# A change to a kernel

A Trainium2 kernel in raw Bass. Each change is traced through the code before it is run; then its result is given, and at the end why.

## The inputs

From the reference program:

~~~python
kernel_name = 'mk_prb_d1_jaxref_r4_5b2987'
~~~

The reference program's inputs, by name, type and shape:

~~~text
L0_attn_hidden_states: float32 [1, 2048, 1024]
L0_attn_in_proj_w: float32 [10304, 1024]
L0_attn_conv_weight: float32 [6144, 4]
L0_attn_conv_bias: float32 [6144]
L0_attn_dt_bias: float32 [64]
L0_attn_A_log: float32 [64]
L0_attn_D: float32 [64]
L0_attn_norm_weight: float32 [4096]
L0_attn_out_proj_w: float32 [1024, 4096]
L0_ffn_W_base: float32 [1024, 1024]
L0_ffn_b_base: float32 [1024]
L0_ffn_W_router: float32 [8, 1024]
L0_ffn_b_router: float32 [8]
L0_ffn_lora_A: float32 [8, 1024, 16]
L0_ffn_lora_B: float32 [8, 16, 1024]
~~~

## The kernel

This version passes the check below. Parts that the changes do not touch are left out, as marked.

~~~python
from contextlib import ExitStack
import concourse.bass as bass
from concourse import mybir
F32 = mybir.dt.float32
F16 = mybir.dt.float16
BF16 = mybir.dt.bfloat16
I32 = mybir.dt.int32
ALU = mybir.AluOpType
ACT = mybir.ActivationFunctionType
AX = mybir.AxisListType
P = 128
L = 2048
DM = 1024
KT = DM // P
H, HD, NS, G = 64, 64, 128, 8
HG = H // G
GC = HG * HD
XT = GC // P
TAPS = 4
NCT = XT + 2
NU = NCT + 4
ST = 512
NC = ST // P
CHUNKS = L // P
HALF = L // 2
STEPS = 2 * G
E, R = 8, 16
ER = E * R
AUX = H + E + ER
EPS = 1e-5
SCALE = 64.0
LN_POW = -0.5
OUT_POW2 = SCALE ** 4
A_DT, A_W, A_ELA, A_ETOT, A_NLA = range(5)
REC_D = 5 * NC * HG
REC_NW = REC_D + HG
REC_LA = REC_NW + XT
PARTS = 3
LAW = 32
REC = REC_LA + NC * LAW // 2
C_ID, C_LE, C_GT, C_NEG, C_HOT, C_K = 0, P, 2 * P, 3 * P, 4 * P, 4 * P + HG * P
CST = C_K + E
CW = NCT * (TAPS + 1)
def at_least(engine, sem, value):
    if isinstance(value, int) and value <= 0:
        return
    engine.wait_ge(sem, value)
def prologue(nc, ext, d, keep):
    xn, Wb, ident32, stage = keep["xn"], keep["W"], keep["ident32"], keep["stage"]
    ORDER = [2, 3, 0, 1]
    rows = [T * NC + c for T in ORDER for c in range(NC)]
    NF = KT + 3
    ring = lambda n: (n + SHIFT - NF) % RING
    order = [KT, KT + 1] + list(range(KT)) + [KT + 2]
    FIRST_SLOTS = NU + XT - NF
    TAKE, LOAD = 5, 3
    with ExitStack() as ctx:
        def sb(name, shape, dt=F32):
            return ctx.enter_context(nc.sbuf_tensor("p_" + name, shape, dt))
        def sem(name):
            return ctx.enter_context(nc.semaphore("p_" + name))
# ... lines 62 to 70 left out
        cst = sb("cst", [P, CST])
# ... lines 72 to 89 left out
        la = sb("la", [P, CHUNKS, H])
# ... lines 91 to 93 left out
        ps = [ctx.enter_context(nc.psum_tensor(f"p_ps{i}", [P, 512], F32)) for i in range(8)]
        PT, PA, PB, PH, PD = ps[0:2], ps[2], ps[3:5], ps[5], ps[6:8]
        s_cst = sem("cst")
# ... lines 97 to 107 left out
        s_dec, s_ddec, s_pdec = sem("dec"), sem("ddec"), sem("pdec")
        block = ctx.enter_context(nc.Block())
        NCST = 8
        @block.sync
        def _(sp):
            def x_row(i):
                sp.dma_start(xrow[:, i % 3, :], ext["x"][rows[i] * P:(rows[i] + 1) * P, :]).then_inc(s_x[i % 3], 16)
# ... lines 115 to 158 left out
        def wview(q, h):
            return Wb[:, FIRST_SLOTS + q, h, 0:4 * AUX if KT <= q < KT + 2 else DM]
        @block.scalar
        def _(act):
            act.wait_ge(s_cst, 16 * NCST)
            nc.scalar.activation(expa[:], alog[:], ACT.Exp).then_inc(s_pdec, 1)
            def split(n):
                q = order[n]
                act.wait_ge(s_w[ring(n)], 16 * (n // RING + 1))
                w = wview(q, 0)
                nc.scalar.activation(w, stage[:, ring(n), 0:w.shape[1]], ACT.Copy, scale=SCALE).then_inc(s_whi, 1)
            for i in range(CHUNKS):
                T, c = i // NC, i % NC
# ... lines 172 to 182 left out
                if i:
                    act.wait_ge(s_hw, i)
                nc.scalar.activation(aux[:], PA[:, 0:AUX], ACT.Copy, scale=1.0 / SCALE).then_inc(s_auxs, 1)
                if i == 0:
                    for n in range(2, NF):
                        split(n)
                if i == TAKE:
                    for q in range(FIRST_SLOTS):
                        b = (q + SHIFT) % RING
                        act.wait_ge(keep["stage_full"][b], 16)
                        nc.scalar.activation(Wb[:, q, 0, :], stage[:, b, :], ACT.Copy, scale=SCALE).then_inc(keep["w_high"], 1)
                act.wait_ge(s_ht, i + 1)
                if i:
                    act.wait_ge(s_base, 2 * i)
                nc.scalar.activation(hwT[:, 0, :], PH[:, 0:P], ACT.Copy).then_inc(s_hh, 1)
            act.wait_ge(s_ddec, 1)
            nc.scalar.activation(tmp[:], tmp[:], ACT.Exp).then_inc(s_pdec, 1)
            act.wait_ge(s_pdec, 2)
            nc.scalar.activation(tmp[:], tmp[:], ACT.Ln, bias=onesf[:, 0:1]).then_inc(s_pdec, 1)
            for n, arr in enumerate((A_ELA, A_W, A_ETOT)):
                for b in range(2):
# ... lines 204 to 211 left out
        def _(pool):
            nc.gpsimd.memset(mhalf[:], LN_POW).then_inc(s_init, 1)
            pool.wait_ge(s_init, 4)
            for i in range(CHUNKS):
                pool.wait_ge(s_ve, i + 1)
                nc.gpsimd.tensor_tensor(rstd[:], veps[:], mhalf[:], ALU.pow).then_inc(s_rs, 1)
        @block.vector
        def _(dve):
            chain = [0]
            s_c = keep["s_chain"]
            def link(ins):
                chain[0] += 1
                ins.then_inc(s_c, 1)
                dve.wait_ge(s_c, chain[0])
            nc.vector.memset(zst[:], 0.0).then_inc(s_init, 1)
            nc.vector.memset(keep["halo"][:], 0.0).then_inc(s_init, 1)
            link(nc.vector.memset(onesf[:], 1.0))
            dve.wait_ge(s_cst, 16 * NCST)
            nc.vector.tensor_copy(ident32[:], cst[:, C_ID:C_ID + P])
            nc.vector.tensor_copy(keep["ident16"][:], cst[:, C_ID:C_ID + P])
            nc.vector.tensor_copy(keep["identb"][:], cst[:, C_ID:C_ID + P])
            nc.vector.tensor_copy(keep["neg"][:], cst[:, C_NEG:C_NEG + P])
            nc.vector.memset(rec[:, :, REC_LA:REC], 0.0)
            link(nc.vector.tensor_copy(keep["hot"][:], cst[:, C_HOT:C_HOT + HG * P]))
            nc.vector.tensor_scalar(nwall[:], nwall[:], SCALE, None, ALU.mult).then_inc(s_init, 1)
            def split(n):
                q = order[n]
                dve.wait_ge(s_whi, n + 1)
                hi, lo = wview(q, 0), wview(q, 1)
                nc.vector.scalar_tensor_tensor(lo, stage[:, ring(n), 0:lo.shape[1]], SCALE, hi,
                                               op0=ALU.mult, op1=ALU.subtract).then_inc(s_wlo, 1)
            def norm(i):
                dve.wait_ge(s_x[i % 3], 16 * (i // 3 + 1))
# ... lines 245 to 247 left out
                if i:
                    dve.wait_ge(s_rs, i)
                nc.vector.tensor_scalar(veps[:], mv[:, 1:2], EPS, None, ALU.add).then_inc(s_ve, 1)
                dve.wait_ge(s_rs, i + 1)
                if i >= 2:
                    dve.wait_ge(s_tr, 2 * (i - 1))
                nc.vector.tensor_scalar(xnrow[:, i % 2, :], xrow[:, i % 3, :], mv[:, 0:1], rstd[:, 0:1],
                                        ALU.subtract, ALU.mult).then_inc(s_xnr, 1)
            def low(i):
                T, c = i // NC, i % NC
                for b in range(2):
                    dve.wait_ge(s_hi, 2 * i + b + 1)
                    hl = xn[:, T % 2, 4 * b:4 * b + 4, :, c * P:(c + 1) * P]
                    nc.vector.tensor_tensor(hl[:, :, 1, :], PT[b][:].rearrange("p (k t) -> p k t", k=4),
                                            hl[:, :, 0, :], ALU.subtract).then_inc(s_lo, 1)
# ... lines 263 to 267 left out
            for i in range(CHUNKS):
# ... lines 269 to 289 left out
                nc.vector.tensor_tensor(hw[:].rearrange("p (e r) -> p e r", r=R),
                                        aux[:, H + E:AUX].rearrange("p (e r) -> p e r", r=R),
                                        gate[:].unsqueeze(2).to_broadcast([P, E, R]), ALU.mult).then_inc(s_hw, 1)
                if i >= 2:
                    dve.wait_ge(s_o[i % 2], 16 * (i // 2))
# ... lines 295 to 304 left out
                if i == TAKE:
                    for q in range(FIRST_SLOTS):
                        dve.wait_ge(keep["w_high"], q + 1)
                        nc.vector.scalar_tensor_tensor(Wb[:, q, 1, :], stage[:, (q + SHIFT) % RING, :], SCALE, Wb[:, q, 0, :],
                                                       op0=ALU.mult, op1=ALU.subtract).then_inc(keep["w_split"], 1)
                dve.wait_ge(s_xb, i + 1)
                for b in range(2):
# ... lines 312 to 314 left out
                last.then_inc(s_or, 1)
            nc.vector.scalar_tensor_tensor(tmp[:], dtraw[:], -1.0, dtraw[:], op0=ALU.mult, op1=ALU.min).then_inc(s_ddec, 1)
            dve.wait_ge(s_pdec, 3)
            link(nc.vector.scalar_tensor_tensor(dtraw[:], dtraw[:], 0.0, tmp[:], op0=ALU.max, op1=ALU.add))
            nc.vector.scalar_tensor_tensor(a_t[:], dtraw[:], -1.0, expa[:].unsqueeze(1).to_broadcast([P, CHUNKS, H]),
                                           op0=ALU.mult, op1=ALU.mult).then_inc(s_ddec, 1)
            def rec4(src, o, w, neg=None):
                dst = rec[:, :, o:o + NC * HG].rearrange("p (f g s) (c h) -> p f s g c h", f=2, s=2, h=HG)
                s4 = src.rearrange("p (f s c) (g h) -> p f s g c h", f=2, s=2, h=HG)
                for f in range(2):
                    for s in range(2):
                        nc.vector.tensor_scalar(dst[:, f, s], s4[:, f, s], w, None, ALU.mult)
            rec4(dtraw[:], A_DT * NC * HG, 1.0)
# ... lines 328 to 333 left out
            for b in range(2):
                dve.wait_ge(s_hi, 2 * CHUNKS + b + 1)
                dve.wait_ge(s_tr, 2 * CHUNKS + b + 1)
                link(nc.vector.tensor_copy(la[:].rearrange("p c h -> p (c h)")[:, b * 512:(b + 1) * 512], PD[b][:]))
                nc.vector.tensor_scalar(la[:, 0, 0:1], la[:, 0, 0:1], 1.0, None, ALU.mult).then_inc(s_ddec, 1)
            dve.wait_ge(s_ddec, 4)
            rec4(la[:], A_NLA * NC * HG, -1.0)
            cur = la
            for n in range(PARTS):
                link(nc.vector.tensor_copy(part[:, n], cur[:]))
                if n + 1 < PARTS:
                    link(nc.vector.tensor_tensor(tmp[:], cur[:], part[:, n], ALU.subtract))
                    cur = tmp
# ... lines 347 to 357 left out
        def _(pe):
            pe.wait_ge(s_init, 4)
            def transposes(i):
                for b in range(2):
                    pe.wait_ge(s_xnr, i + 1)
                    if i:
                        pe.wait_ge(s_lo, 2 * (i - 1) + b + 1)
                    for k in range(4):
                        last = nc.tensor.transpose(PT[b][:, k * P:(k + 1) * P], xnrow[:, i % 2, (4 * b + k) * P:(4 * b + k + 1) * P], ident32[:])
                    last.then_inc(s_tr, 1)
            def three(out, lhs, rhs, first, stop):
                for n, (a, b) in enumerate(((0, 0), (0, 1), (1, 0))):
                    last = nc.tensor.matmul(out, lhs(a), rhs(b), start=first and n == 0, stop=stop and n == 2)
                return last
            transposes(0)
            for i in range(CHUNKS):
                T, c = i // NC, i % NC
                pe.wait_ge(s_lo, 2 * (i + 1))
                def xl(k):
                    return lambda h: xn[:, T % 2, k, h, c * P:(c + 1) * P]
# ... lines 378 to 389 left out
                for b in range(2):
# ... lines 391 to 394 left out
                    if b == 0:
                        pe.wait_ge(s_hw, i + 1)
                        if i:
                            pe.wait_ge(s_hl, i)
                        nc.tensor.transpose(PH[:, 0:P], hw[:], ident32[:]).then_inc(s_ht, 1)
                pe.wait_ge(s_hl, i + 1)
                if i == 0:
                    pe.wait_ge(s_wlo, NF)
                for b in range(2):
                    three(PB[b][:], lambda h: hwT[:, h, :], lambda h: Wb[:, FIRST_SLOTS + KT + 2, h, b * 512:(b + 1) * 512],
                          False, True).then_inc(s_base, 1)
            pe.wait_ge(s_ddec, 2)
            for n, mat in enumerate((cst[:, C_LE:C_LE + P], cst[:, C_GT:C_GT + P], onesf[:])):
                for b in range(2):
# ... lines 409 to 412 left out
                    nc.tensor.matmul(PD[b][:], mat, a_t[:].rearrange("p c h -> p (c h)")[:, b * 512:(b + 1) * 512],
                                     start=True, stop=True).then_inc(s_tr, 1)
OUT_SLOTS = [NU + n for n in range(XT)]
SPLITS = {(0, 0, 1): OUT_SLOTS[:2], (0, 1, 0): OUT_SLOTS[2:], (0, 2, 1): [0, 1], (0, 3, 0): [2, 3],
          (0, 3, 1): [4], (1, 0, 1): [5, 6], (1, 1, 0): [7], (1, 1, 1): [8, 9]}
SILU_MID, SILU_END = {1: [0, 1], 2: [3, 4], 3: [5, 6, 7]}, {1: [2]}
STREAM = [q for key in sorted(SPLITS) for q in SPLITS[key]]
NSTREAM = len(STREAM)
RING = 3
SHIFT = (NSTREAM - NU) % RING
FIRST_USES = [sum((q + SHIFT) % RING == r for q in range(NU)) for r in range(RING)]
STEP_USES = [len(range(r, NSTREAM, RING)) for r in range(RING)]
def loads_into(ring, j, b):
    return FIRST_USES[ring] + j * STEP_USES[ring] + b // RING + 1
def entries_back(b):
    return RING if b >= RING else b + NSTREAM - max(x for x in range(NSTREAM) if x % RING == b)
FILL = (1, 1, 1, 2)
HALVES = sum(FILL)
def units_done(c, place):
    first = c * HALVES + sum(FILL[:place])
    return [h // 2 for h in range(first, first + FILL[place]) if h % 2]
def main_loop(nc, ext, d, keep):
    xn, W, ident32, stage = keep["xn"], keep["W"], keep["ident32"], keep["stage"]
    ident16, identb, neg, hot, cw, halo = (keep[k] for k in ("ident16", "identb", "neg", "hot", "cw", "halo"))
    with ExitStack() as ctx:
        def sb(name, shape, dt=F32):
            return ctx.enter_context(nc.sbuf_tensor("m_" + name, shape, dt))
        def sem(name):
            return ctx.enter_context(nc.semaphore("m_" + name))
        acc = sb("acc", [P, 2, NC, DM])
# ... lines 443 to 451 left out
        dtx = sb("dtx", [P, GC])
        dx16 = sb("dx16", [P, 2, GC], F16)
        wx16 = sb("wx16", [P, 2, GC], F16)
        dec = sb("dec", [P, HG, P])
        g16 = sb("g16", [P, 2, HG, P], F16)
        y = sb("y", [P, GC])
        z16 = sb("z16", [P, 2, GC], F16)
        zT16 = sb("zT16", [P, 2, XT, P], F16)
        bs16 = sb("bs16", [P, 2, P], F16)
        laT = sb("laT", [NC * LAW, 2, P], BF16)
        rec = sb("rec", [P, 2, REC])
        cwg = sb("cwg", [P, CW])
        norms = sb("norms", [P, 7])
        sumsq, var, rstd, mhalf = norms[:, 0:2], norms[:, 2:4], norms[:, 4:6], norms[:, 6:7]
        ps = [ctx.enter_context(nc.psum_tensor(f"m_ps{i}", [P, 512], F32)) for i in range(8)]
        p_proj, p_out, p_x, p_misc, p_dec, p_y, p_v = ps[0:2], ps[2], ps[3], ps[4], ps[5], ps[6], ps[7]
# ... lines 468 to 471 left out
        p_cb = p_misc[:, 2 * P:3 * P]
# ... lines 473 to 476 left out
        acc_stored = [sem("acc_stored0"), sem("acc_stored1")]
        xn_full = [sem("xn_full0"), sem("xn_full1")]
        state_full, state_stored = sem("state_full"), sem("state_stored")
        proj_done, xtr_done, misc_done, dec_done, inter_done, snew_done, intra_done, ztr_done, out_done = (
            sem(n) for n in ("proj_done", "xtr_done", "misc_done", "dec_done", "inter_done", "snew_done",
                             "intra_done", "ztr_done", "out_done"))
        la_tr = sem("la_tr")
        w_high, w_split = keep["w_high"], keep["w_split"]
        proj_evac, silu_done, bc_high, xs_ready, misc_evac, dx_high, exp_done, wx_high, g_high, sq_done, z_high, st_high = (
            sem(n) for n in ("proj_evac", "silu_done", "bc_high", "xs_ready", "misc_evac", "dx_high",
                             "exp_done", "wx_high", "g_high", "sq_done", "z_high", "st_high"))
        la_ready, sg_ready = sem("la_ready"), sem("sg_ready")
        cw_ready, halo_in, conv_step, conv_done, bc_split, dtx_done, dx_split, t_done, ydx_done, wx_split, g_done, g_split, st_scaled, st_done, st_split, y_done, z_done, var_done, z_split, zt_evac, acc_done = (
            sem(n) for n in ("cw_ready", "halo_in", "conv_step", "conv_done", "bc_split", "dtx_done",
                             "dx_split", "t_done", "ydx_done", "wx_split", "g_done", "g_split", "st_scaled",
                             "st_done", "st_split", "y_done", "z_done", "var_done", "z_split", "zt_evac", "acc_done"))
        wx_done, skip_done, rstd_done, mhalf_ready = (sem(n) for n in ("wx_done", "skip_done", "rstd_done", "mhalf_ready"))
        block = ctx.enter_context(nc.Block())
        def record(s, n, c):
            o = (n * NC + c) * HG
            return rec[:, s, o:o + HG]
        def heads(ap):
            return ap.rearrange("p (h q) -> p h q", q=HD)
        def per_head(row):
            return row.unsqueeze(2).to_broadcast([P, HG, HD])
        def splits_before(j, q):
            return NU + j * NSTREAM + STREAM.index(q) + 1
        def steps(engine, body):
            body(0, False)
            with engine.Fori(1, STEPS - 1) as j:
                body(j, False)
            body(STEPS - 1, True)
        @block.sync
        def _(sp):
            def weights(n, src, ring, back):
                at_least(sp, w_split, n - back + 1)
                sp.dma_start(stage[:, ring, :], src).then_inc(stage_full[ring], 16)
            def record_in(s, j):
                if not (isinstance(j, int) and j == 0):
                    at_least(sp, z_split, 8 * j - NC * (1 - s))
                sp.dma_start(rec[:, s, :], d["rec"][:, bass.ds(2 * j + s, 1), :]).then_inc(rec_full[s], 16)
            def state_load(j, g):
                at_least(sp, st_done, 8 * (j - 1) + 1)
                sp.dma_start(state_in[:], d["state"][bass.ds(g, 1), :, :].rearrange("a p c -> p (a c)")).then_inc(state_full, 16)
# ... lines 521 to 529 left out
            def stream(j, g, gnext, lo, hi):
                for b in range(lo, hi):
                    q = STREAM[b]
                    src = (ext["w_out"][bass.ds(g, 1), q - NU] if q >= NU else ext["w_proj"][bass.ds(gnext, 1), q])
                    weights(NU + j * NSTREAM + b, src.rearrange("a p n -> p (a n)"), b % RING,
                            entries_back(b))
# ... lines 536 to 589 left out
        def _(act):
            def split_high(j, n, q, ring, count):
# ... lines 592 to 600 left out
                if q < NU:
                    nc.scalar.activation(w, stage[:, ring, :], ACT.Copy, scale=SCALE).then_inc(w_high, 1)
                else:
                    nw = rec[:, 0, REC_NW + q - NU:REC_NW + q - NU + 1]
                    nc.scalar.activation(w, stage[:, ring, :], ACT.Copy, scale=nw).then_inc(w_high, 1)
            def unit_out(v, q, k):
                act.wait_ge(proj_done, NU * v + q + 1)
                if q < NCT:
                    at_least(act, conv_done, NCT * v + q - 1)
                    nc.scalar.activation(raw[:, q % 2, TAPS - 1:], p_proj[q % 2][:], ACT.Copy,
                                         scale=1.0 / SCALE).then_inc(proj_evac, 1)
                else:
                    at_least(act, z_done, NC * (v - 1) + q - NCT + 1)
                    nc.scalar.activation(sg[:, q - NCT, :], p_proj[q % 2][:], ACT.Copy,
                                         scale=1.0 / SCALE).then_inc(proj_evac, 1)
            def gate_silu(v, q):
                act.wait_ge(proj_evac, NU * v + q + 1)
                nc.scalar.activation(sg[:, q - NCT, :], sg[:, q - NCT, :], ACT.Silu).then_inc(sg_ready, 1)
            def silu(v, vp, q):
                if q >= NCT:
                    gate_silu(v, q)
                    return
                act.wait_ge(conv_done, NCT * v + q + 1)
                if q < XT:
                    if q == 0:
                        at_least(act, xtr_done, NC * (v - 1))
                    nc.scalar.activation(xT[:, vp, q, :], conv[:, q % 2, :], ACT.Silu).then_inc(silu_done, 1)
                else:
                    nc.scalar.activation(conv[:, q % 2, :], conv[:, q % 2, :], ACT.Silu).then_inc(silu_done, 1)
                    act.wait_ge(silu_done, NCT * v + q + 1)
                    if q == XT:
                        at_least(act, inter_done, NC * (v - 1))
                        at_least(act, misc_done, NC * (v - 1))
                    nc.scalar.activation(bc[:, vp, q - XT, 0, :], conv[:, q % 2, :], ACT.Copy).then_inc(bc_high, 1)
            def state_high(k, src):
                at_least(act, inter_done, k)
                nc.scalar.activation(st16[:, 0, :], src, ACT.Copy).then_inc(st_high, 1)
            def decay_exps(k, s, c, b):
                act.wait_ge(dec_done, 2 * k + b + 1)
                if b == 0:
                    at_least(act, g_split, k)
                for h in range(4):
                    i = 4 * b + h
                    last = nc.scalar.activation(dec[:, i, :], p_dec[:, h * P:(h + 1) * P], ACT.Exp,
                                                bias=record(s, A_NLA, c)[:, i:i + 1])
                last.then_inc(exp_done, 1)
            def la_out(v, vp):
                act.wait_ge(la_tr, v + 1)
                at_least(act, dec_done, 2 * NC * (v - 1))
                nc.scalar.activation(laT[:, vp, :], p_la, ACT.Copy).then_inc(la_ready, 1)
            def weights_high(j, s, c, place, last):
                for q in SPLITS.get((s, c, place), []):
                    if q >= NU or not last:
                        b = STREAM.index(q)
                        split_high(j, NU + j * NSTREAM + b, q, b % RING, loads_into(b % RING, j, b))
# ... lines 656 to 672 left out
            def body(j, last):
                for s in range(2):
                    ahead = not (last and s == 1)
                    v = 2 * j + s
                    for c in range(NC):
                        k = 8 * j + NC * s + c
                        units = lambda place: units_done(c, place) if ahead else []
                        silus = lambda which: which.get(c, []) if ahead else []
                        if c == NC - 1 and ahead:
                            la_out(v + 1, 1 - s)
                        act.wait_ge(xtr_done, k + 1)
                        at_least(act, z_split, k)
                        nc.scalar.activation(xs[:], p_x[:], ACT.Copy).then_inc(xs_ready, 1)
                        act.wait_ge(misc_done, k + 1)
                        at_least(act, snew_done, k)
                        nc.scalar.activation(bs16[:], p_bs, ACT.Copy).then_inc(misc_evac, 1)
# ... lines 689 to 697 left out
                        nc.scalar.activation(wx16[:, 0, :], dtx[:], ACT.Copy).then_inc(wx_high, 1)
                        act.wait_ge(g_done, k + 1)
                        at_least(act, intra_done, k)
                        nc.scalar.activation(g16[:, 0], dec[:], ACT.Copy).then_inc(g_high, 1)
                        for q in units(1):
                            unit_out(v + 1, q, k)
# ... lines 704 to 715 left out
                            unit_out(v + 1, q, k)
                        act.wait_ge(y_done, k + 1)
                        at_least(act, ztr_done, k)
                        nc.scalar.activation(z16[:, 1, :], y[:], ACT.Square, accum_out=sumsq[:, c % 2:c % 2 + 1]).then_inc(sq_done, 1)
                        act.wait_ge(z_done, k + 1)
                        nc.scalar.activation(z16[:, 0, :], xs[:], ACT.Copy).then_inc(z_high, 1)
                        weights_high(j, s, c, 1, last)
                        for q in silus(SILU_END):
                            silu(v + 1, (s + 1) % 2, q)
                        if c == NC - 1 and ahead:
                            act.wait_ge(rec_full[1 - s], 16 * (j + 1) if s == 0 else 16 * (j + 2))
                        if c < NC - 1 or ahead:
                            decay_exps(k + 1, s if c < NC - 1 else 1 - s, (c + 1) % NC, 0)
                        for q in units(3):
                            unit_out(v + 1, q, k)
            steps(act, body)
        @block.gpsimd
        def _(pool):
            nc.gpsimd.memset(mhalf, LN_POW).then_inc(mhalf_ready, 1)
            pool.wait_ge(mhalf_ready, 1)
            def body(j, last):
                for s in range(2):
                    for c in range(NC):
# ... lines 739 to 742 left out
                        nc.gpsimd.tensor_tensor(heads(dtx[:]), heads(dtx[:]), per_head(record(s, A_W, c)),
                                                ALU.mult).then_inc(wx_done, 1)
                        nc.gpsimd.tensor_tensor(heads(xs[:]), heads(xs[:]), per_head(rec[:, s, REC_D:REC_D + HG]),
                                                ALU.mult).then_inc(skip_done, 1)
                        pool.wait_ge(var_done, k + 1)
                        at_least(pool, acc_done, 2 * (k - 1))
# ... lines 749 to 752 left out
        def _(dve):
            def split_low(q, ring, n):
                dve.wait_ge(w_high, n + 1)
                sc = SCALE if q < NU else rec[:, 0, REC_NW + q - NU:REC_NW + q - NU + 1]
                nc.vector.scalar_tensor_tensor(W[:, q, 1, :], stage[:, ring, :], sc, W[:, q, 0, :],
                                               op0=ALU.mult, op1=ALU.subtract).then_inc(w_split, 1)
            def weights_low(j, s, c, place, last):
                for q in SPLITS.get((s, c, place), []):
                    if q >= NU or not last:
                        b = STREAM.index(q)
                        split_low(q, b % RING, NU + j * NSTREAM + b)
            def group_constants(j):
                at_least(dve, conv_done, 2 * NCT * j)
                g = j % G
                nc.vector.tensor_copy(cwg[:], cw[:, bass.ds(g * CW, CW)]).then_inc(cw_ready, 1)
                dve.wait_ge(cw_ready, j + 1)
            def convolve(j, s, q):
# ... lines 770 to 780 left out
                nc.vector.tensor_copy(r[:, 0:n], carried).then_inc(halo_in, 1)
                nc.vector.tensor_scalar(a, r[:, n:n + ST], w(n), w(TAPS), ALU.mult, ALU.add).then_inc(conv_step, 1)
                dve.wait_ge(halo_in, NCT * v + q + 1)
                for t in range(n - 1, -1, -1):
# ... lines 785 to 789 left out
            def bc_low(v, vp, q):
                dve.wait_ge(bc_high, 2 * v + q - XT + 1)
                nc.vector.tensor_tensor(bc[:, vp, q - XT, 1, :], conv[:, q % 2, :], bc[:, vp, q - XT, 0, :],
                                        ALU.subtract).then_inc(bc_split, 1)
            def state_low(k, src):
                dve.wait_ge(st_high, k + 1)
                nc.vector.tensor_tensor(st16[:, 1, :], src, st16[:, 0, :], ALU.subtract).then_inc(st_split, 1)
            def zt_out(k):
                dve.wait_ge(ztr_done, k + 1)
                at_least(dve, out_done, 2 * k)
                nc.vector.tensor_copy(zT16[:], p_zT).then_inc(zt_evac, 1)
            def add_out(k, b, s, c):
                dve.wait_ge(out_done, 2 * k + b + 1)
                if b == 0:
                    dve.wait_ge(rstd_done, k + 1)
                o = acc[:, s, c, b * 512:(b + 1) * 512]
                nc.vector.scalar_tensor_tensor(o, p_out[:], rstd[:, c % 2:c % 2 + 1], o, op0=ALU.mult,
                                               op1=ALU.add).then_inc(acc_done, 1)
# ... lines 808 to 817 left out
            def body(j, last):
                for s in range(2):
# ... lines 820 to 822 left out
                    for c in range(NC):
# ... lines 824 to 832 left out
                        nc.vector.tensor_tensor(heads(dtx[:]), heads(xs[:]), per_head(record(s, A_DT, c)),
                                                ALU.mult).then_inc(dtx_done, 1)
                        dve.wait_ge(dx_high, k + 1)
                        nc.vector.tensor_tensor(dx16[:, 1, :], dtx[:], dx16[:, 0, :], ALU.subtract).then_inc(dx_split, 1)
                        dve.wait_ge(inter_done, k + 1)
                        at_least(dve, sq_done, k)
                        nc.vector.tensor_tensor(heads(y[:]), heads(p_v[:]), per_head(record(s, A_ELA, c)),
                                                ALU.mult).then_inc(t_done, 1)
                        if not first:
                            zt_out(k - 1)
                        weights_low(j, s, c, 0, last)
                        dve.wait_ge(exp_done, 2 * k + 2)
                        nc.vector.tensor_tensor(dec[:], dec[:], p_cb.unsqueeze(1).to_broadcast([P, HG, P]),
                                                ALU.mult).then_inc(g_done, 1)
                        dve.wait_ge(wx_high, k + 1)
                        nc.vector.tensor_tensor(wx16[:, 1, :], dtx[:], wx16[:, 0, :], ALU.subtract).then_inc(wx_split, 1)
                        dve.wait_ge(skip_done, k + 1)
                        dve.wait_ge(t_done, k + 1)
                        nc.vector.tensor_tensor(y[:], y[:], xs[:], ALU.add).then_inc(ydx_done, 1)
                        dve.wait_ge(g_high, k + 1)
                        nc.vector.tensor_tensor(g16[:, 1], dec[:], g16[:, 0], ALU.subtract).then_inc(g_split, 1)
                        if not first:
                            if c == 1:
# ... lines 856 to 860 left out
                        nc.vector.tensor_tensor(heads(state[:]), heads(src[:]), per_head(record(s, A_ETOT, c)),
                                                ALU.mult).then_inc(st_scaled, 1)
                        for q in units_done(c - 1, 3) if ahead and c else []:
                            if q < NCT:
# ... lines 865 to 870 left out
                        if not (last and s == 1 and c == NC - 1):
                            dve.wait_ge(st_done, k + 1)
                            state_low(k + 1, state_in[:] if (s == 1 and c == NC - 1) else state[:])
                        dve.wait_ge(intra_done, k + 1)
                        dve.wait_ge(ydx_done, k + 1)
                        nc.vector.tensor_tensor(y[:], y[:], p_y[:], ALU.add).then_inc(y_done, 1)
                        if c == 0:
                            dve.wait_ge(sg_ready, NC * v + 2)
                        elif c == 2:
                            dve.wait_ge(sg_ready, NC * v + NC)
                        dve.wait_ge(y_done, k + 1)
                        nc.vector.scalar_tensor_tensor(xs[:], y[:], SCALE, sg[:, c, :], op0=ALU.mult,
                                                       op1=ALU.mult).then_inc(z_done, 1)
                        dve.wait_ge(sq_done, k + 1)
                        at_least(dve, rstd_done, k - 1)
                        nc.vector.tensor_scalar(var[:, c % 2:c % 2 + 1], sumsq[:, c % 2:c % 2 + 1], OUT_POW2 / GC,
                                                EPS * OUT_POW2, ALU.mult, ALU.add).then_inc(var_done, 1)
                        dve.wait_ge(z_high, k + 1)
                        nc.vector.tensor_tensor(z16[:, 1, :], xs[:], z16[:, 0, :], ALU.subtract).then_inc(z_split, 1)
# ... lines 890 to 900 left out
        def _(pe):
            def three(out, lhs, rhs, first, stop):
                for n, (a, b) in enumerate(((0, 0), (0, 1), (1, 0))):
                    last = nc.tensor.matmul(out, lhs(a), rhs(b), start=first and n == 0, stop=stop and n == 2)
                return last
            def half_unit(v, vp, h, ready):
                q, part = h // 2, h % 2
                out = p_proj[q % 2][:]
                if part == 0:
                    at_least(pe, proj_evac, NU * v + q - 1)
                    at_least(pe, w_split, ready(min(q, NCT) if q < NCT else NU - 1))
                for k in range(4 * part, 4 * part + 4):
                    if q < NCT:
                        last = three(out, lambda x: W[:, q, x, k * P:(k + 1) * P], lambda x: xn[:, vp, k, x, :],
                                     k == 0, k == KT - 1)
                    else:
                        t = (q - NCT) * P
                        last = three(out, lambda x: xn[:, vp, k, x, t:t + P],
                                     lambda x: W[:, NCT + k // 2, x, (k % 2) * 512:(k % 2 + 1) * 512],
                                     k == 0, k == KT - 1)
                if part:
                    last.then_inc(proj_done, 1)
            def out_half(k, b, fresh=None):
                at_least(pe, acc_done, 2 * k + b)
                for i in range(XT):
                    if fresh is not None:
                        pe.wait_ge(w_split, splits_before(fresh, NU + i))
                    last = three(p_out[:], lambda x: zT16[:, x, i, :],
                                 lambda x: W[:, NU + i, x, b * 512:(b + 1) * 512], i == 0, i == XT - 1)
                last.then_inc(out_done, 1)
            def gated_transposes(k):
                pe.wait_ge(z_split, k + 1)
                for x in range(2):
                    for i in range(XT):
                        last = nc.tensor.transpose(p_zT[:, x, i, :], z16[:, x, i * P:(i + 1) * P], ident16[:])
                last.then_inc(ztr_done, 1)
            def la_transpose(v, s, arrived):
                pe.wait_ge(rec_full[s], arrived)
                at_least(pe, g_done, NC * v - 1)
                nc.tensor.transpose(p_la, rec[:, s, REC_LA:REC].bitcast(BF16), identb[:]).then_inc(la_tr, 1)
            def decays(k, v, s, c, b):
                if b == 0 and c == 0:
                    pe.wait_ge(la_ready, v + 1)
                at_least(pe, exp_done, 2 * k + b)
                nc.tensor.matmul(p_dec[:], identb[:], neg[:].unsqueeze(1).to_broadcast([P, 4, P]), start=True, stop=False)
                rows = slice(c * LAW, (c + 1) * LAW)
                for h in range(4):
                    i = 4 * b + h
                    last = nc.tensor.matmul(p_dec[:, h * P:(h + 1) * P], hot[rows, i * P:(i + 1) * P], laT[rows, s, :],
                                            start=False, stop=h == 3)
                last.then_inc(dec_done, 1)
            for h in range(2 * NU):
                half_unit(0, 0, h, lambda q: q + 1)
            la_transpose(0, 0, 16)
            decays(0, 0, 0, 0, 0)
            def body(j, last_step):
                for s in range(2):
# ... lines 958 to 961 left out
                    for c in range(NC):
# ... lines 963 to 965 left out
                        def fill(place, lo=0, hi=9):
                            if ahead:
                                h0 = c * HALVES + sum(FILL[:place])
                                for h in range(h0 + lo, h0 + min(FILL[place], hi)):
                                    if h == 0:
                                        at_least(pe, xn_full[1 - s], 16 * ((j if s == 0 else j + 1) // G))
                                    half_unit(v + 1, 1 - s, h, ready)
                        if c == NC - 1 and ahead:
                            la_transpose(v + 1, 1 - s, 16 * (j + 1) if s == 0 else 16 * (j + 2))
                        if c == 0:
                            pe.wait_ge(silu_done, NCT * v + XT)
                        at_least(pe, zt_evac, k - 1)
                        for i in range(XT):
                            last = nc.tensor.transpose(p_x[:, i * P:(i + 1) * P], xT[:, s, i, t], ident32[:])
                        last.then_inc(xtr_done, 1)
                        if c == 0:
                            pe.wait_ge(bc_split, 2 * (v + 1))
                        if c == NC - 1 and ahead:
                            pe.wait_ge(la_ready, v + 2)
                        elif c == 0:
                            pe.wait_ge(la_ready, v + 1)
                        at_least(pe, g_done, k)
                        for x in range(2):
                            nc.tensor.transpose(p_bs[:, x, :], bc[:, s, 0, x, t], ident16[:])
                        three(p_cb, lambda x: bc[:, s, 0, x, t], lambda x: bc[:, s, 1, x, t], True, True).then_inc(misc_done, 1)
                        fill(0)
                        decays(k, v, s, c, 1)
                        pe.wait_ge(misc_evac, k + 1)
                        pe.wait_ge(st_split, k + 1)
                        at_least(pe, st_done, k)
                        three(p_v[:], lambda x: bc[:, s, 1, x, t], lambda x: st16[:, x, :], True, True).then_inc(inter_done, 1)
                        if not first:
                            pe.wait_ge(xs_ready, k + 1)
# ... lines 999 to 1004 left out
                        pe.wait_ge(wx_split, k + 1)
                        three(p_v[:], lambda x: bs16[:, x, :], lambda x: wx16[:, x, :], True, True).then_inc(snew_done, 1)
                        fill(2)
                        if not first:
                            out_half(k - 1, 1)
                        pe.wait_ge(g_split, k + 1)
                        pe.wait_ge(dx_split, k + 1)
                        at_least(pe, y_done, k)
                        for h in range(HG):
                            o = slice(h * HD, (h + 1) * HD)
                            last = three(p_y[:, o], lambda x: g16[:, x, h, :], lambda x: dx16[:, x, o], True, True)
                        last.then_inc(intra_done, 1)
                        if c < NC - 1:
                            decays(k + 1, v, s, c + 1, 0)
                        elif ahead:
                            decays(k + 1, v + 1, 1 - s, 0, 0)
                        fill(3)
            steps(pe, body)
            gated_transposes(STEPS * 8 - 1)
# ... lines 1024 to 1026 left out
def layer(nc, ext, out):
    d = {
        "xn": nc.dram_tensor("xn_scratch", [2, P, KT * 2 * ST], F16).ap(),
        "rec": nc.dram_tensor("rec_scratch", [P, 2 * STEPS, REC], F32).ap(),
        "state": nc.dram_tensor("state_scratch", [G, P, GC], F32).ap(),
        "part_out": nc.dram_tensor("part_scratch", [L, DM], F32).ap(),
        "out": out,
    }
    with ExitStack() as ctx:
        def sb(name, shape, dt=F32):
            return ctx.enter_context(nc.sbuf_tensor(name, shape, dt))
        keep = {
            "xn": sb("xn_hl", [P, 2, KT, 2, ST], F16),
            "W": sb("W_hl", [P, NU + XT, 2, DM], F16),
            "stage": sb("stage_w", [P, RING, DM]),
            "ident32": sb("ident32", [P, P]),
            "ident16": sb("ident16", [P, P], F16),
            "identb": sb("identb", [P, P], BF16),
            "neg": sb("neg", [P, P], BF16),
            "hot": sb("hot", [P, HG * P], BF16),
            "cw": sb("cw", [P, G * CW]),
            "halo": sb("halo", [P, G * NCT * (TAPS - 1)]),
            "s_chain": ctx.enter_context(nc.semaphore("s_chain")),
            "stage_full": [ctx.enter_context(nc.semaphore(f"stage_full{r}")) for r in range(RING)],
            "w_high": ctx.enter_context(nc.semaphore("w_high")),
            "w_split": ctx.enter_context(nc.semaphore("w_split")),
# ... lines 1053 to 1055 left out
def kernel(**inputs):
# ... lines 1057 to 1060 left out
    I = H * HD
    w = a["attn_in_proj_w"]
    def k_major(rows):
        return rows.T.reshape(KT, P, -1).transpose(1, 0, 2)
    proj, conv = [], []
    cw = np.concatenate([a["attn_conv_weight"], a["attn_conv_bias"][:, None]], 1)
# ... lines 1067 to 1073 left out
    aux = k_major(aux).reshape(P, 2, 4 * AUX).transpose(1, 0, 2)
    r = np.arange(P)
    cst = np.zeros((P, CST), np.float32)
    cst[:, C_ID:C_ID + P] = np.eye(P)
    cst[:, C_LE:C_LE + P] = r[:, None] <= r[None, :]
    cst[:, C_GT:C_GT + P] = r[:, None] > r[None, :]
    cst[:, C_NEG:C_NEG + P] = np.where(r[:, None] > r[None, :], -1e38, 0.0)
    for n in range(PARTS):
        for h in range(HG):
            for c in range(NC):
                cst[c * LAW + n * HG + h, C_HOT + h * P:C_HOT + (h + 1) * P] = 1
    cst[:, C_K:] = np.arange(1, E + 1)
    arrays = {
# ... lines 1087 to 1098 left out
    ext = {k[3:]: nc.dram_tensor(k, v.shape, mybir.dt.from_np(v.dtype), kind="ExternalInput").ap() for k, v in arrays.items()}
    out = nc.dram_tensor("out_0", (L, DM), F32, kind="ExternalOutput").ap()
# ... lines 1101 to 1104 left out
~~~

## The check

Each version is built for the chip and then run in the instruction-level simulator with its race detector on. The run must end, and the outputs must be finite and agree with the reference within bounds. A version can fail by a data race, a semaphore race, a deadlock, NaN or inf, wrong values, a read of memory that it has not written, or a refusal by the build. The simulator fills memory that was never written with NaN and refuses most reads of bytes that still belong to an earlier tile. The race detector takes semaphore waits and drains, with what follows from them, as order. Queue order serves between TensorE's matmuls and transposes, except in the row-tile case below; on another engine it does not order a compute instruction's write after an earlier compute instruction's read, whatever the distance. It also counts as data races, when nothing orders them, two engines on one PSUM bank and 32-partition quadrant, reads included; two matmuls from different row tiles of one tiling mode into one bank and quadrant; and two Pool instructions in which different Q7 cores both read or both write the same 16 partitions, the cores being counted from each operand's start partition. A wait on an engine's compute instruction covers its earlier compute instructions. Most reads of SBUF or PSUM bytes last written under another tensor's name are refused, padding included.

## Change 1, to the kernel above

~~~diff
--- before.py
+++ after.py
@@ -38,7 +38,7 @@
 PARTS = 3
 LAW = 32
 REC = REC_LA + NC * LAW // 2
-C_ID, C_LE, C_GT, C_NEG, C_HOT, C_K = 0, P, 2 * P, 3 * P, 4 * P, 4 * P + HG * P
+C_ID, C_LE, C_GT, C_HOT, C_K = 0, P, 2 * P, 3 * P, 3 * P + HG * P
 CST = C_K + E
 CW = NCT * (TAPS + 1)
 def at_least(engine, sem, value):
@@ -230,7 +230,7 @@
             nc.vector.tensor_copy(ident32[:], cst[:, C_ID:C_ID + P])
             nc.vector.tensor_copy(keep["ident16"][:], cst[:, C_ID:C_ID + P])
             nc.vector.tensor_copy(keep["identb"][:], cst[:, C_ID:C_ID + P])
-            nc.vector.tensor_copy(keep["neg"][:], cst[:, C_NEG:C_NEG + P])
+            nc.vector.tensor_copy(keep["le"][:], cst[:, C_LE:C_LE + P])
             nc.vector.memset(rec[:, :, REC_LA:REC], 0.0)
             link(nc.vector.tensor_copy(keep["hot"][:], cst[:, C_HOT:C_HOT + HG * P]))
             nc.vector.tensor_scalar(nwall[:], nwall[:], SCALE, None, ALU.mult).then_inc(s_init, 1)
@@ -318,7 +318,7 @@
             link(nc.vector.scalar_tensor_tensor(dtraw[:], dtraw[:], 0.0, tmp[:], op0=ALU.max, op1=ALU.add))
             nc.vector.scalar_tensor_tensor(a_t[:], dtraw[:], -1.0, expa[:].unsqueeze(1).to_broadcast([P, CHUNKS, H]),
                                            op0=ALU.mult, op1=ALU.mult).then_inc(s_ddec, 1)
-            def rec4(src, o, w, neg=None):
+            def rec4(src, o, w):
                 dst = rec[:, :, o:o + NC * HG].rearrange("p (f g s) (c h) -> p f s g c h", f=2, s=2, h=HG)
                 s4 = src.rearrange("p (f s c) (g h) -> p f s g c h", f=2, s=2, h=HG)
                 for f in range(2):
@@ -433,7 +433,7 @@
     return [h // 2 for h in range(first, first + FILL[place]) if h % 2]
 def main_loop(nc, ext, d, keep):
     xn, W, ident32, stage = keep["xn"], keep["W"], keep["ident32"], keep["stage"]
-    ident16, identb, neg, hot, cw, halo = (keep[k] for k in ("ident16", "identb", "neg", "hot", "cw", "halo"))
+    ident16, identb, le, hot, cw, halo = (keep[k] for k in ("ident16", "identb", "le", "hot", "cw", "halo"))
     with ExitStack() as ctx:
         def sb(name, shape, dt=F32):
             return ctx.enter_context(nc.sbuf_tensor("m_" + name, shape, dt))
@@ -455,6 +455,7 @@
         dec = sb("dec", [P, HG, P])
         g16 = sb("g16", [P, 2, HG, P], F16)
         y = sb("y", [P, GC])
+        cb = g16[:, 1].rearrange("p h t -> p (h t)")[:, 0:2 * P].bitcast(F32)
         z16 = sb("z16", [P, 2, GC], F16)
         zT16 = sb("zT16", [P, 2, XT, P], F16)
         bs16 = sb("bs16", [P, 2, P], F16)
@@ -480,7 +481,7 @@
         proj_done, xtr_done, misc_done, dec_done, inter_done, snew_done, intra_done, ztr_done, out_done = (
             sem(n) for n in ("proj_done", "xtr_done", "misc_done", "dec_done", "inter_done", "snew_done",
                              "intra_done", "ztr_done", "out_done"))
-        la_tr = sem("la_tr")
+        la_tr, cb_done = sem("la_tr"), sem("cb_done")
         w_high, w_split = keep["w_high"], keep["w_split"]
         proj_evac, silu_done, bc_high, xs_ready, misc_evac, dx_high, exp_done, wx_high, g_high, sq_done, z_high, st_high = (
             sem(n) for n in ("proj_evac", "silu_done", "bc_high", "xs_ready", "misc_evac", "dx_high",
@@ -678,8 +679,6 @@
                         k = 8 * j + NC * s + c
                         units = lambda place: units_done(c, place) if ahead else []
                         silus = lambda which: which.get(c, []) if ahead else []
-                        if c == NC - 1 and ahead:
-                            la_out(v + 1, 1 - s)
                         act.wait_ge(xtr_done, k + 1)
                         at_least(act, z_split, k)
                         nc.scalar.activation(xs[:], p_x[:], ACT.Copy).then_inc(xs_ready, 1)
@@ -719,13 +718,15 @@
                         nc.scalar.activation(z16[:, 1, :], y[:], ACT.Square, accum_out=sumsq[:, c % 2:c % 2 + 1]).then_inc(sq_done, 1)
                         act.wait_ge(z_done, k + 1)
                         nc.scalar.activation(z16[:, 0, :], xs[:], ACT.Copy).then_inc(z_high, 1)
-                        weights_high(j, s, c, 1, last)
-                        for q in silus(SILU_END):
-                            silu(v + 1, (s + 1) % 2, q)
+                        if c == NC - 2 and ahead:
+                            la_out(v + 1, 1 - s)
                         if c == NC - 1 and ahead:
                             act.wait_ge(rec_full[1 - s], 16 * (j + 1) if s == 0 else 16 * (j + 2))
                         if c < NC - 1 or ahead:
                             decay_exps(k + 1, s if c < NC - 1 else 1 - s, (c + 1) % NC, 0)
+                        weights_high(j, s, c, 1, last)
+                        for q in silus(SILU_END):
+                            silu(v + 1, (s + 1) % 2, q)
                         for q in units(3):
                             unit_out(v + 1, q, k)
             steps(act, body)
@@ -840,10 +841,14 @@
                                                 ALU.mult).then_inc(t_done, 1)
                         if not first:
                             zt_out(k - 1)
+                        dve.wait_ge(misc_done, k + 1)
+                        at_least(dve, intra_done, k)
+                        nc.vector.tensor_tensor(cb, p_cb, le[:], ALU.mult).then_inc(cb_done, 1)
                         weights_low(j, s, c, 0, last)
+                        dve.wait_ge(cb_done, k + 1)
                         dve.wait_ge(exp_done, 2 * k + 2)
-                        nc.vector.tensor_tensor(dec[:], dec[:], p_cb.unsqueeze(1).to_broadcast([P, HG, P]),
-                                                ALU.mult).then_inc(g_done, 1)
+                        nc.vector.scalar_tensor_tensor(dec[:], dec[:], 1.0, cb.unsqueeze(1).to_broadcast([P, HG, P]),
+                                                       op0=ALU.min, op1=ALU.mult).then_inc(g_done, 1)
                         dve.wait_ge(wx_high, k + 1)
                         nc.vector.tensor_tensor(wx16[:, 1, :], dtx[:], wx16[:, 0, :], ALU.subtract).then_inc(wx_split, 1)
                         dve.wait_ge(skip_done, k + 1)
@@ -936,18 +941,17 @@
                 last.then_inc(ztr_done, 1)
             def la_transpose(v, s, arrived):
                 pe.wait_ge(rec_full[s], arrived)
-                at_least(pe, g_done, NC * v - 1)
+                at_least(pe, cb_done, NC * v - 1)
                 nc.tensor.transpose(p_la, rec[:, s, REC_LA:REC].bitcast(BF16), identb[:]).then_inc(la_tr, 1)
             def decays(k, v, s, c, b):
                 if b == 0 and c == 0:
                     pe.wait_ge(la_ready, v + 1)
                 at_least(pe, exp_done, 2 * k + b)
-                nc.tensor.matmul(p_dec[:], identb[:], neg[:].unsqueeze(1).to_broadcast([P, 4, P]), start=True, stop=False)
                 rows = slice(c * LAW, (c + 1) * LAW)
                 for h in range(4):
                     i = 4 * b + h
                     last = nc.tensor.matmul(p_dec[:, h * P:(h + 1) * P], hot[rows, i * P:(i + 1) * P], laT[rows, s, :],
-                                            start=False, stop=h == 3)
+                                            start=True, stop=True)
                 last.then_inc(dec_done, 1)
             for h in range(2 * NU):
                 half_unit(0, 0, h, lambda q: q + 1)
@@ -970,8 +974,6 @@
                                     if h == 0:
                                         at_least(pe, xn_full[1 - s], 16 * ((j if s == 0 else j + 1) // G))
                                     half_unit(v + 1, 1 - s, h, ready)
-                        if c == NC - 1 and ahead:
-                            la_transpose(v + 1, 1 - s, 16 * (j + 1) if s == 0 else 16 * (j + 2))
                         if c == 0:
                             pe.wait_ge(silu_done, NCT * v + XT)
                         at_least(pe, zt_evac, k - 1)
@@ -984,7 +986,7 @@
                             pe.wait_ge(la_ready, v + 2)
                         elif c == 0:
                             pe.wait_ge(la_ready, v + 1)
-                        at_least(pe, g_done, k)
+                        at_least(pe, cb_done, k)
                         for x in range(2):
                             nc.tensor.transpose(p_bs[:, x, :], bc[:, s, 0, x, t], ident16[:])
                         three(p_cb, lambda x: bc[:, s, 0, x, t], lambda x: bc[:, s, 1, x, t], True, True).then_inc(misc_done, 1)
@@ -1014,6 +1016,8 @@
                             o = slice(h * HD, (h + 1) * HD)
                             last = three(p_y[:, o], lambda x: g16[:, x, h, :], lambda x: dx16[:, x, o], True, True)
                         last.then_inc(intra_done, 1)
+                        if c == NC - 2 and ahead:
+                            la_transpose(v + 1, 1 - s, 16 * (j + 1) if s == 0 else 16 * (j + 2))
                         if c < NC - 1:
                             decays(k + 1, v, s, c + 1, 0)
                         elif ahead:
@@ -1042,7 +1046,7 @@
             "ident32": sb("ident32", [P, P]),
             "ident16": sb("ident16", [P, P], F16),
             "identb": sb("identb", [P, P], BF16),
-            "neg": sb("neg", [P, P], BF16),
+            "le": sb("le", [P, P], BF16),
             "hot": sb("hot", [P, HG * P], BF16),
             "cw": sb("cw", [P, G * CW]),
             "halo": sb("halo", [P, G * NCT * (TAPS - 1)]),
@@ -1077,7 +1081,6 @@
     cst[:, C_ID:C_ID + P] = np.eye(P)
     cst[:, C_LE:C_LE + P] = r[:, None] <= r[None, :]
     cst[:, C_GT:C_GT + P] = r[:, None] > r[None, :]
-    cst[:, C_NEG:C_NEG + P] = np.where(r[:, None] > r[None, :], -1e38, 0.0)
     for n in range(PARTS):
         for h in range(HG):
             for c in range(NC):
~~~

### Trace

1. The diff, in order.
 - `C_NEG` goes; `C_HOT` and `C_K` move down by P.
 - The prologue copies `C_LE` into bf16 `keep["le"]` in place of `neg`, and `rec4` loses an unused argument.
 - `cb` is a view of `g16[:, 1]`, and `cb_done` is a new semaphore.
 - ACT: `la_out` moves from the start of c=3 to after `z_high` of c=2. `weights_high(..., 1, ...)` and `silu` of `SILU_END` move behind `decay_exps(k+1, ..., 0)`.
 - DVE: a new product `p_cb * le` goes into `cb`; `dec` becomes min(dec, 1) * cb.
 - PE: `la_transpose` and the p_misc guard wait on `cb_done`; the mask matmul in `decays` goes and each head uses start=True; `la_transpose` moves behind intra of c=2.
 - Host: the NEG fill goes.

2. Constants. The order is now ID 0, LE 128, GT 256, HOT 384, K 384+1024=1408, and CST is 1416. The host fills by the same names. `le` is P by P bf16, the size of `neg`, and is written in the prologue under its own name, as `hot` is. The cst loads are among the left-out lines. No printed use of `C_NEG` survives.

3. Is the `cb` view well formed? `g16[:, 1]` flattens to 1024 fp16 per partition; the slice of 256 is 512 bytes, or 128 fp32. It starts 2048 bytes into `g16`, a multiple of 4 from the base. The tensor name stays `g16`, so no foreign-name read arises. The broadcast to [P, HG, P] matches `dec`.

4. Can `cb` overwrite `g16[:, 1]` under PE? Intra(k-1) reads it. DVE has `at_least(dve, intra_done, k)` first. At k=0 there is no earlier reader; at k=5 it waits for 5, which means intra(4); at the last k=127 it waits for 127. Intra(k-1) itself waited for `g_split` k, so the earlier DVE write is ordered too.

5. Can `g_split` overwrite `cb` while the `dec` product reads it? The product increments `g_done`. ACT waits `g_done` k+1, writes `g16[:, 0]` and increments `g_high`; DVE waits `g_high` k+1 before writing `g16[:, 1]`. The read of `cb` comes first through that chain. The same-engine read after write has `dve.wait_ge(cb_done, k + 1)`.

6. PSUM bank of `p_cb`. It lies in `p_misc`; `p_bs` and `p_la` are defined in left-out lines, and their guards suggest the same bank. The old DVE read waited `exp_done` 2k+2, behind ACT's `bs16` copy. The new one waits `misc_done` k+1, which ACT also waits for. Could the two reads meet? The Trainium skill's page on PSUM states that two engines reading one bank and quadrant collide. DVE, however, passed `inter_done` k+1 just before `t_done`, and PE issues the inter matmul after `misc_evac` k+1, which the `bs16` copy increments. So the ACT read is complete first.

7. PE rewriting `p_misc`. Chunk k waits `cb_done` k, which is the product of chunk k-1; its `bs16` read was covered by `misc_evac` k. The large product now reads SBUF only, so replacing `g_done` loses no PSUM protection. Intra(k-1) waited `g_split` k as well.

8. The moved `la_transpose`. For v=0, c=2, k=2 it waits `cb_done` NC*1-1=3, the product of chunk 2, which `g_split` 3 already implies. It writes `p_la`. ACT reads it after `z_high` of k=2 with `la_tr` 2, which is v+1+1. PE at c=3 waits `la_ready` v+2=2 before the next `p_bs` write, and DVE's next `p_cb` read needs that chunk's `misc_done`. For v=1 the numbers are 7, 3 and 3. For the last v, `ahead` is false in all three places. The initial transpose at v=0 is consumed before c=0 by `la_ready` 1.

9. `laT[:, 1-s]` overwrite. `la_out(v+1)` waits `dec_done` 8v, all decays through v-1, the last readers of that half. The decays of v+1 wait `la_ready` v+2. Both hold with the earlier position.

10. Does the earlier `rec_full` wait close a cycle? `record_in` for (j, s) needs `z_split` 8j-4(1-s): for v+1=2 that is 4, the end of v=0, met before c=2 of v=1. Sync's place for these calls is left out. If one sat behind a load needing the (s,2,1) split, the moved ACT order would matter; the printed lines do not show that.

11. Can the delayed `weights_high` starve PE? ACT at c waits for `dec_done` 2(k+1)+1, given by PE after intra(k) and before fill(3). Work before it in PE must not need the place-1 splits of c. Slots 8 and 9 are split at (1,1,1); half 12, unit 6, needs them in fill(2) of c=2, later than decays at the end of c=1. Output slots split at (0,0,1) cannot be needed by the chunk preceding its own decays. Slot 5 is split at (1,0,1) and used from half 10. `SILU_END` feeds later conv and transposes, also behind those decays. No cycle appears.

12. `decay_exps` moved up overwrites `dec`. It waits `g_split` k+1, which follows both readers of chunk k. For the next v, `rec_full[1-s]` is still waited before the bias read.

13. `decays` without the mask. Four matmuls write columns h*128 with start=True. Each first_mm clears bits of the whole bank, not data, as the Trainium skill's page on PSUM says, and none accumulates afterwards. All four use row tile c*32. The next row tile enters p_dec only after `exp_done` 2(k+1), so different row tiles do not meet there.

14. Values. The mask kept partition s <= column t, which is `C_LE`. There, la_t - la_s is not positive beyond rounding, so min with 1 changes nothing material. Elsewhere exp can be large, even inf; min gives 1 and the zero in `cb` gives 0. There is no inf times 0. Whether inf arises depends on inputs that are not printed. It would exist only inside `dec` between ACT and DVE, since `g_high` reads after the product.

15. Operand legality. The new tensor_tensor has one PSUM input, a bf16 SBUF input and an fp32 SBUF output. The new scalar_tensor_tensor has two SBUF inputs, both starting at partition 0. Both are legal.

16. Weighing. The riskiest access is DVE's early read of `p_cb` beside ACT's `p_bs` read; `dve.wait_ge(inter_done, k + 1)` with PE's `misc_evac` wait closes it. Remaining doubts are a transient inf in `dec` and sync's hidden order. The forecast is a pass.

Verdict before the run: it passes the check (chance of passing: 76 in 100).

### Result

The version produced NaN or inf.

~~~text
NonfiniteError: dt.float32@m_ps5_set:[[512, 128], [1, 128]]_acted has 2288 nonfinite elements, 13.96484375%
~~~

## Trying a fix

The message names the ScalarE result on `m_ps5`, a 128 by 128 block of `p_dec`: 2288 of 16384 elements, 13.96 %, are nonfinite. That is one head's `ACT.Exp` in `decay_exps`. Its argument is la_t - la_s, and la falls along a chunk, so for s > t it is positive and beyond about 88 exp gives inf. Deleting the `neg` matmul in `decays` set this off; `op0=ALU.min` comes after the exponential. Step 14 saw the possible inf but took it as harmless. The argument must be bounded before Exp. A Relu of la_s - la_t, then Exp with scale -1, does so without bringing the mask matmul back. The bias must then be +la, and the in-place Exp needs a wait.

~~~diff
--- before.py
+++ after.py
@@ -338,5 +338,5 @@
                 nc.vector.tensor_scalar(la[:, 0, 0:1], la[:, 0, 0:1], 1.0, None, ALU.mult).then_inc(s_ddec, 1)
             dve.wait_ge(s_ddec, 4)
-            rec4(la[:], A_NLA * NC * HG, -1.0)
+            rec4(la[:], A_NLA * NC * HG, 1.0)
             cur = la
             for n in range(PARTS):
@@ -482,5 +482,5 @@
             sem(n) for n in ("proj_done", "xtr_done", "misc_done", "dec_done", "inter_done", "snew_done",
                              "intra_done", "ztr_done", "out_done"))
-        la_tr, cb_done = sem("la_tr"), sem("cb_done")
+        la_tr, cb_done, clip_done = sem("la_tr"), sem("cb_done"), sem("clip_done")
         w_high, w_split = keep["w_high"], keep["w_split"]
         proj_evac, silu_done, bc_high, xs_ready, misc_evac, dx_high, exp_done, wx_high, g_high, sq_done, z_high, st_high = (
@@ -643,7 +643,10 @@
                 for h in range(4):
                     i = 4 * b + h
-                    last = nc.scalar.activation(dec[:, i, :], p_dec[:, h * P:(h + 1) * P], ACT.Exp,
-                                                bias=record(s, A_NLA, c)[:, i:i + 1])
-                last.then_inc(exp_done, 1)
+                    last = nc.scalar.activation(dec[:, i, :], p_dec[:, h * P:(h + 1) * P], ACT.Relu,
+                                                bias=record(s, A_NLA, c)[:, i:i + 1], scale=-1.0)
+                last.then_inc(clip_done, 1)
+                act.wait_ge(clip_done, 2 * k + b + 1)
+                half = dec[:, 4 * b:4 * b + 4, :]
+                nc.scalar.activation(half, half, ACT.Exp, scale=-1.0).then_inc(exp_done, 1)
             def la_out(v, vp):
                 act.wait_ge(la_tr, v + 1)
~~~

Exp now sees only -max(la_s - la_t, 0), so its result is at most 1; below the diagonal it is 1 and `le` zeroes it in `cb`. `clip_done` orders the Relu writes before the in-place Exp, and `exp_done` still follows every read of `p_dec` and `rec`. The risks are a left-out use of `A_NLA` with its old sign, one more semaphore, and a fault in the moved orders that the inf hid. A pass is likelier than not. Chance of passing: 83 in 100.

The patched version passed the check.

The run confirms that bounding the argument before `ACT.Exp` removes the nonfinite values and that outputs agree; it was not run on a chip. The patch cures the fault and keeps the change, at the price of one more ACT pass. The forecast's "every read of `p_dec` and `rec`" holds only for the reads in `decay_exps`: Pool and DVE read `rec` later. The `ALU.min` with 1.0 is now redundant, and `A_NLA` holds +la.

## Why change 1 failed

The deciding rule is the check's own: NaN or inf fails a version, and the run shows that this holds on the way too. Before the change, -1e38 from the `neg` matmul kept each masked exponent far below 0. On a chip, by the code's arithmetic, min(inf, 1) * 0 is 0, so likely only the checker objects; that was not run.

The trace in hindsight. Step 14 reached the place and let it go: "Elsewhere exp can be large, even inf; min gives 1 and the zero in `cb` gives 0." It judged the final product only. It took an inf "only inside `dec` between ACT and DVE" as harmless, although the check lists "NaN or inf" among the failures without limiting it to the outputs. Step 16 then listed it as a remaining doubt and ranked PSUM timing above it.

The printed code pointed to the overflow. The `C_NEG` fill put -1e38 exactly where row > column, and `a_t` is never positive, so removing the mask leaves a sum over up to 127 positions as a positive exponent. The input values are not printed, so certainty was not available, but a positive exponent with no bound should have outweighed a closed bank conflict.

The patched version keeps the waits and the `cb` scheme of steps 4 to 8, and it passed with them.

To carry over. When a mask added before an exponential is replaced by a clamp and a zero factor after it, bound the exponent in the masked region as well, unless it cannot overflow there. A check that rejects inf on the way fails an overflow at the exponential's own output, whatever a later min or multiplication does.
